# A change to a kernel

A Trainium2 kernel in raw Bass. Each change is traced through the code before it is run; then its result is given, and at the end why.

## The kernel

This version passes the check below. Parts that the changes do not touch are left out, as marked.

~~~python
import concourse.bass as bass
from concourse import mybir
from contextlib import ExitStack
import itertools
ALU = mybir.AluOpType
ACT = mybir.ActivationFunctionType
AX = mybir.AxisListType
F32 = mybir.dt.float32
F32R = mybir.dt.float32r
BF16 = mybir.dt.bfloat16
I32 = mybir.dt.int32
P = 128
TOK = 4096
D = 256
KD = D // P
TILE = 512
SUB = TILE // P
TILES = TOK // TILE
E = 16
TOP_K = 4
# ... lines 21 to 41 left out
HEADS = 16
HD = D // HEADS
SEQ = 1024
BATCH = TOK // SEQ
QT = SEQ // P
VW = 32
BIG = -1e30
QUAD = P // VW
QUADS = HEADS // QUAD
SPLIT = 3
# ... lines 52 to 66 left out
def load_rows_y(pool, u, y_sb, y_used, y_loaded, y_dram):
# ... lines 68 to 70 left out
    rows = y_dram[u * P * TOP_K:(u + 1) * P * TOP_K, :].rearrange("(p k) d -> p k d", k=TOP_K)
    pool.dma_start(y_sb[:, r, :, :], rows).then_inc(y_loaded[r], 16)
def add_pair(dve, u, xs, y_sb, y_loaded, cw_at, add_step, y_used):
# ... lines 74 to 76 left out
    for k in range(TOP_K):
        for s in range(2):
# ... lines 79 to 81 left out
            last = dve.scalar_tensor_tensor(out=row, in0=y_sb[:, (u + s) % ring, k, :], scalar=cw_at[:, u + s, k:k + 1], in1=row,
                                            op0=ALU.mult, op1=ALU.add)
            last.then_inc(add_step if k < TOP_K - 1 else y_used, 1)
def project_phase(nc, name, before, x_in, w_qkv, b_qkv, q_dram, k_dram, v_sb, stack0, first_loaded, consts, combine=None, lookup=None):
# ... lines 86 to 92 stand in the diff
        def sb(n, shape, dt=F32):
            return ctx.enter_context(nc.sbuf_tensor(f"{name}_{n}", shape, dt))
        def ps(n, shape, dt=F32):
            return ctx.enter_context(nc.psum_tensor(f"{name}_{n}", shape, dt))
        used = PhaseSemaphores(nc)
        def sem(n):
            return used.new(f"{name}_{n}")
# ... lines 100 to 108 left out
        rstd = sb("rstd", [P, 2, SUB])
        shift = sb("shift", [P, 2, SUB])
# ... lines 111 to 117 stand in the diff
            bv_parts = sb("bv_parts", [1, 2, D], F32R)
            ones = sb("ones", [1, P], F32R)
            bv_hi_ready = sem("bv_hi_ready")
# ... lines 121 to 127 stand in the diff
        w_hi_ready = sem("w_hi_ready")
        w_ready = sem("w_ready")
        ones_ready = sem("ones_ready")
# ... lines 131 to 142 left out
        rest_ready = sem("rest_ready")
        second_ready = sem("second_ready")
        parts_ready = sem("parts_ready")
        qk_stored = [sem("qk_stored0"), sem("qk_stored1")]
        v_full = sem("v_full")
        v_ready = sem("v_ready")
        if combine:
# ... lines 150 to 152 left out
            y_used = sem("y_used")
            add_step = sem("add_step")
# ... lines 155 to 161 stand in the diff
            TAIL = INTER - (CHUNKS - 1) * P
            WIDE = CHUNKS * 3 * D
# ... lines 164 to 184 stand in the diff
            found_ready = sem("found_ready")
            found_stored = [sem("found_stored0"), sem("found_stored1")]
        x_in_v = x_in.rearrange("(t s p) d -> t p s d", p=P, s=SUB)
        v_v = v_sb[:, :].rearrange("p (b h k w) -> p b h k w", b=BATCH, h=HEADS, k=QT)
        def x_complete(engine, t):
            engine.wait_ge(x_loaded[t % RX], 16 * (t // RX + 1))
# ... lines 191 to 197 stand in the diff
            return w[:, n, :, :].rearrange("p k (m d h) -> p (k m) d h", d=HD, h=HEADS // KD) if n < 2 else w[:, n, :, :]
        def by_dim(w, n):
            return w[:, n, :, :].rearrange("p k (m h d) -> p (k m) d h", d=HD, h=HEADS // KD) if n < 2 else w[:, n, :, :]
        with nc.Block() as block:
            @block.sync
            def _(sp):
# ... lines 204 to 209 left out
                def load_idx(c):
                    slot = idx_int[:, idx_slot(c), :]
# ... lines 212 to 219 stand in the diff
                        sp.dma_start(slot[:, 2 * D:3 * D], idx[2][c * P:(c + 1) * P, :]).then_inc(loaded, 16)
                    else:
                        sp.wait_ge(idx_padded, 1)
                        for m in range(2):
# ... lines 224 to 235 stand in the diff
                for t in range(1, RX):
                    load_x(t)
                if biased:
                    for n in range(2):
                        for m in range(KD):
                            some = b_qkv[n][m * P:(m + 1) * P].rearrange("(h d) -> d h", d=HD)
                            sp.dma_start(b_col[:, 2 * n + m:2 * n + m + 1], some, allow_slow_non_contiguous=True).then_inc(b_loaded, 16)
# ... lines 243 to 250 stand in the diff
                        x_complete(sp, t)
                        sp.dma_start(x_out_v[t, :, :, :], x_sb[:, t % RX, :, :]).then_inc(x_stored[t % RX], 16)
                    if lookup:
# ... lines 254 to 258 left out
                    for m in range(4):
                        dram = (q_dram, k_dram)[m // 2]
                        sp.wait_ge(parts_ready, t * 4 + m + 1)
                        sp.dma_start(dram[t // 2, m % KD, :, :, (t % 2) * TILE:(t % 2 + 1) * TILE].rearrange("l r t -> r l t"),
# ... lines 263 to 268 stand in the diff
                    for r in range(2):
                        sp.wait_ge(found_stored[r], 16 * len(range(r, PIECES, 2)))
# ... lines 271 to 276 left out
            def _(pool):
                def rstd_of(n):
# ... lines 279 to 285 left out
                    pool.wait_ge(rstd_ready, n + 1)
                    pool.wait_ge(minus_ready, n + 1)
# ... lines 288 to 306 stand in the diff
                    for n, (a, b) in enumerate(pairs):
                        last = pe.matmul(out, a, b, start=(n == 0), stop=(n == len(pairs) - 1))
                    return last
                def x_turn(n, kd):
                    use = KD * n + kd
                    pe.wait_ge(xn_ready, n + 1)
                    if use >= TB:
                        pe.wait_ge(t_free, use - TB + 1)
# ... lines 315 to 317 left out
                def project(t, m):
                    if t:
                        pe.wait_ge(rest_ready, (t - 1) * 4 + m + 1)
                    n, cols = m // 2, slice((m % 2) * P, (m % 2 + 1) * P)
                    pairs = []
                    for kd in range(KD):
                        pairs += [(w_hi[:, n, kd, cols], xT_hi[:, t % 2, kd, :]), (w_hi[:, n, kd, cols], xT_lo[:, t % 2, kd, :]),
# ... lines 325 to 332 stand in the diff
                        for kd in range(KD):
                            pairs += [(xT_hi[:, t % 2, kd, toks], w_hi[:, 2, kd, :]), (xT_hi[:, t % 2, kd, toks], w_lo[:, 2, kd, :]),
# ... lines 335 to 365 stand in the diff
                for t in range(TILES):
                    pe.wait_ge(t_free, KD * t + KD)
# ... lines 368 to 383 left out
            def _(act):
                def copy_part(out, m, ps_):
                    if biased:
                        return act.activation(out, ps_, ACT.Identity, bias=b_col[:, m:m + 1])
                    return act.activation(out, ps_, ACT.Copy)
                def first(t, m):
                    act.wait_ge(qk_full, 4 * t + m + 1)
                    if t >= 2:
                        act.wait_ge(qk_stored[t % 2], 64 * (t // 2))
# ... lines 393 to 404 stand in the diff
                    if n >= 2:
# ... lines 406 to 410 left out
                def x_hi(n, kd):
# ... lines 412 to 473 stand in the diff
                    dve.wait_ge(x_loaded[t % RX], 16 * (t // RX + 1))
                    add_pair(dve, t * SUB + 2 * pair, x_sb[:, t % RX, 2 * pair:2 * pair + 2, :], y_sb, y_loaded, cw_at, add_step, y_used)
                def find_moments(n):
# ... lines 477 to 487 left out
                    dve.tensor_scalar(minus[:, :], moments[:, :, 0], -1.0, None, ALU.mult).then_inc(minus_ready, 1)
                def x_lo(n, kd):
                    dve.wait_ge(xh_ready, KD * n + kd + 1)
                    dve.tensor_tensor(xT_lo[:, n % 2, kd, :], t_ps[:, (KD * n + kd) % TB, :], xT_hi[:, n % 2, kd, :].bitcast(F32),
# ... lines 492 to 523 stand in the diff
                        dve.wait_ge(lut_step, 2 * l - 1)
                        dve.tensor_tensor(lut_rest[:, l - 1, :], lut_rest[:, l - 2, :] if l > 1 else lut_row[:, :], lut_part[:, l - 1, :],
                                          ALU.subtract).then_inc(lut_step, 1)
# ... lines 527 to 596 stand in the diff
TURN_AFTER = 2
STEPS = [(half, j) for half in range(2) for j in range((half + 1) * SUB)]
def step_queries(half, j):
    first = max(half * TILE, j * P)
# ... lines 601 to 606 left out
    last = [0] * banks
# ... lines 608 to 631 left out
def load_stack(sp, n, q_dram, k_dram, q_to, k_to, loaded):
    b, quad = divmod(n, QUADS)
    q_v, k_v = (x[b, quad // 2, :, :, :].rearrange("l (d q h) t -> (l d) q (h t)", d=HD, h=QUAD)[:, quad % 2, :] for x in (q_dram, k_dram))
    for at, ql, kl, count in STACK:
        to = slice(at * HD, (at + count) * HD)
        sp.dma_start(q_to[to, :, :], q_v[ql * HD:(ql + count) * HD, :]).then_inc(loaded, 16)
        sp.dma_start(k_to[to, :, :], k_v[kl * HD:(kl + count) * HD, :]).then_inc(loaded, 16)
def heads_phase(nc, name, before, q_dram, k_dram, v_sb, stack0, first_loaded, o_dram, inv_dram, x_in, x_out, w_o, b_o, consts):
    ident, identb = consts["ident"], consts["identb"]
    R = 3
    NQ = BATCH * QUADS
    UNITS = QUAD * QT
    PIECES = QUAD * len(STEPS)
# ... lines 645 to 647 left out
    DEPTH = 6 * HD
    ROWS = DEPTH + SPLIT
# ... lines 650 to 654 left out
    biased = b_o is not None
# ... lines 656 to 669 left out
    with ExitStack() as ctx:
        def sb(n, shape, dt=F32):
            return ctx.enter_context(nc.sbuf_tensor(f"{name}_{n}", shape, dt))
        def ps(n, shape, dt=F32):
            return ctx.enter_context(nc.psum_tensor(f"{name}_{n}", shape, dt))
        used = PhaseSemaphores(nc)
        def sem(n):
            return used.new(f"{name}_{n}")
# ... lines 678 to 705 left out
        ones_ready = sem("ones_ready")
# ... lines 707 to 711 left out
        parts_ready = sem("parts_ready")
# ... lines 713 to 730 left out
        own_ready = sem("own_ready")
# ... lines 732 to 898 left out
                def normalise(t, kd):
                    pool.wait_ge(rows_loaded[t % RS][kd], 16 * (t // RS + 1))
                    pool.wait_ge(inv_loaded[t % RB][kd], 16 * (t // RB + 1))
                    rows = rows_of(t)[:, kd, :]
                    pool.tensor_tensor(rows, rows, inv_all[:, t % RB, kd, :], ALU.mult).then_inc(early_ready, 1)
# ... lines 904 to 1064 left out
                def normalise(t, kd):
                    dve.wait_ge(rows_loaded[t % RS][kd], 16 * (t // RS + 1))
                    dve.wait_ge(inv_loaded[t % RB][kd], 16 * (t // RB + 1))
                    rows = rows_of(t)[:, kd, :]
                    dve.tensor_tensor(rows, rows, inv_all[:, t % RB, kd, :], ALU.mult).then_inc(late_ready, 1)
# ... lines 1070 to 1152 left out
    def sb(n, shape, dt=F32):
        return ctx.enter_context(nc.sbuf_tensor(n, shape, dt))
    ident = sb("ident", [P, P])
    identb = sb("identb", [P, P], BF16)
# ... lines 1157 to 1174 left out
    ident, eps, neg_half = consts["ident"], consts["eps"], consts["neg_half"]
# ... lines 1176 to 1189 left out
        def sb(n, shape, dt=F32):
            return ctx.enter_context(nc.sbuf_tensor(f"{name}_{n}", shape, dt))
        def ps(n, shape, dt=F32):
            return ctx.enter_context(nc.psum_tensor(f"{name}_{n}", shape, dt))
        used = PhaseSemaphores(nc)
        def sem(n):
            return used.new(f"{name}_{n}")
# ... lines 1197 to 1207 left out
        gate = sb("gate", [P, 2, TILE])
# ... lines 1209 to 1232 left out
        ones = sb("ones", [P, P], BF16)
# ... lines 1234 to 1385 left out
                def rstd_of(n):
                    pool.wait_ge(moments_done, n + 1)
                    pool.tensor_tensor(var_eps[:, :], moments[:, :, 1], eps[:, :], ALU.add).then_inc(var_done, 1)
                    pool.wait_ge(var_done, n + 1)
                    pool.tensor_tensor(rstd[:, :], var_eps[:, :], neg_half[:, :], ALU.pow).then_inc(rstd_ready, 1)
# ... lines 1391 to 1433 left out
                def chain(out, pairs, start, stop):
                    for n, (a, b) in enumerate(pairs):
                        last = pe.matmul(out, a, b, start=(start and n == 0), stop=(stop and n == len(pairs) - 1))
                    return last
# ... lines 1438 to 1531 left out
                def x_hi(n, kd):
                    act.wait_ge(t_full, TURN["x", n, kd] + 1)
                    act.activation(xT_hi[:, n % 2, kd, :], t_ps[:, :], ACT.Copy).then_inc(xh_ready, 1)
# ... lines 1535 to 1591 left out
                def x_lo(n, kd):
                    dve.wait_ge(xh_ready, KD * n + kd + 1)
                    dve.tensor_tensor(xT_lo[:, n % 2, kd, :], t_ps[:, :], xT_hi[:, n % 2, kd, :].bitcast(F32), ALU.subtract)\
                       .then_inc(t_free, 1)
# ... lines 1596 to 1794 left out
    ident = consts["ident"]
# ... lines 1796 to 1799 left out
    RI = 2 * AHEAD
    PE_ENGINE, SP_ENGINE, ACT_ENGINE = mybir.EngineType.PE, mybir.EngineType.SP, mybir.EngineType.Activation
    with ExitStack() as ctx:
        def sb(n, shape, dt=F32):
            return ctx.enter_context(nc.sbuf_tensor(f"{name}_{n}", shape, dt))
        def ps(n, shape, dt=F32):
            return ctx.enter_context(nc.psum_tensor(f"{name}_{n}", shape, dt))
        used = PhaseSemaphores(nc)
        def sem(n):
            return used.new(f"{name}_{n}")
# ... lines 1810 to 1812 left out
        gate = sb("gate", [P, 2, P])
# ... lines 1814 to 1913 left out
                def x_hi(s):
                    act.wait_ge(x_full, s + 1)
                    if s >= RH:
                        act.wait_ge(gu_full, s - RH + 1)
                    act.activation(xT_hi[:, s % RH, :, :].rearrange("p k t -> p (k t)"), xT_ps[:, s % 2, 0:D], ACT.Copy).then_inc(xh_ready, 1)
# ... lines 1919 to 1950 left out
                def x_lo(s):
                    dve.wait_ge(xh_ready, s + 1)
                    dve.tensor_tensor(xT_lo[:, s % RH, :, :].rearrange("p k t -> p (k t)"), xT_ps[:, s % 2, 0:D],
                                      xT_hi[:, s % RH, :, :].rearrange("p k t -> p (k t)").bitcast(F32), ALU.subtract).then_inc(xl_ready, 1)
# ... lines 1955 to 1985 left out
def lut_phase(nc, name, before, x_in, x_out, w_dram, inter, consts, combine=None):
    ident, eps, neg_half = consts["ident"], consts["eps"], consts["neg_half"]
    NC = -(-inter // P)
    FULL = NC - 1
    HALF = P // 2
# ... lines 1991 to 1997 left out
    with ExitStack() as ctx:
        def sb(n, shape, dt=F32):
            return ctx.enter_context(nc.sbuf_tensor(f"{name}_{n}", shape, dt))
        def ps(n, shape, dt=F32):
            return ctx.enter_context(nc.psum_tensor(f"{name}_{n}", shape, dt))
        used = PhaseSemaphores(nc)
        def sem(n):
            return used.new(f"{name}_{n}")
# ... lines 2006 to 2018 left out
        gate = sb("gate", [P, 2, TILE])
# ... lines 2020 to 2061 left out
        with nc.Block() as block:
# ... lines 2063 to 2096 left out
                def gather(u):
                    load_rows_y(pool, u, y_sb, y_used, y_loaded, y_dram)
# ... lines 2099 to 2108 left out
                def chain(out, pairs, start, stop):
                    for n, (a, b) in enumerate(pairs):
                        last = pe.matmul(out, a, b, start=(start and n == 0), stop=(stop and n == len(pairs) - 1))
                    return last
# ... lines 2113 to 2176 left out
            def _(act):
# ... lines 2178 to 2185 left out
                def x_hi(n, kd):
                    act.wait_ge(t_full, TURN["x", n, kd] + 1)
                    act.activation(xT_hi[:, n % 2, kd, :], t_ps[:, :], ACT.Copy).then_inc(xh_ready, 1)
# ... lines 2189 to 2204 left out
                def split_hi(c):
                    act.wait_ge(raw_loaded[c], 16)
                    act.activation(w_hi[:, c, :], w_raw[:, c, :], ACT.Copy).then_inc(w_hi_ready, 1)
# ... lines 2208 to 2229 left out
            def _(dve):
                def combine_rows(t, pair):
                    dve.wait_ge(x_loaded[t % RX], 16 * (t // RX + 1))
                    add_pair(dve, t * SUB + 2 * pair, x_sb[:, t % RX, 2 * pair:2 * pair + 2, :], y_sb, y_loaded, cw_at, add_step, y_used)
                def find_moments(n):
# ... lines 2235 to 2247 left out
                    dve.tensor_scalar(minus[:, :], moments[:, :, 0], -1.0, None, ALU.mult).then_inc(minus_ready, 1)
                def x_lo(n, kd):
                    dve.wait_ge(xh_ready, KD * n + kd + 1)
                    dve.tensor_tensor(xT_lo[:, n % 2, kd, :], t_ps[:, :], xT_hi[:, n % 2, kd, :].bitcast(F32), ALU.subtract)\
                       .then_inc(t_free, 1)
                def product(g):
# ... lines 2254 to 2260 left out
                    up = u_ps[:, g % 2, :] if c < FULL else g_ps[lower, g % 2, :]
                    dve.scalar_tensor_tensor(out=hid[rows, g % 2, :], in0=gate[rows, g % 2, :], scalar=GAIN, in1=up,
                                             op0=ALU.mult, op1=ALU.mult).then_inc(hid_ready, 1)
                def hidden_lo(g):
                    rows = rows_of(g % NC)
# ... lines 2266 to 2277 left out
                def split_lo(c):
                    dve.wait_ge(w_hi_ready, c + 1)
                    dve.tensor_tensor(w_lo[:, c, :], w_raw[:, c, :], w_hi[:, c, :].bitcast(F32), ALU.subtract).then_inc(w_ready, 1)
# ... lines 2281 to 2313 left out
def attention_phase(nc, name, before, x_in, x_out, q_dram, k_dram, o_dram, inv_dram, w_qkv, b_qkv, w_o, b_o, consts, combine=None, lookup=None):
    with ExitStack() as ctx:
        v_sb = ctx.enter_context(nc.sbuf_tensor(f"{name}_v_sb", [P, BATCH * HEADS * QT * VW], F32))
# ... lines 2317 to 2322 left out
def macaron(nc, t, out):
    def dram(name, shape, dt=F32):
        return nc.dram_tensor(name, shape, dt, kind="Internal").ap()
    INTER = t["L1_ffn_gate_idx"].shape[1]
    CHUNKS = -(-INTER // P)
    x1, x2, x4, x5 = (dram(f"x{n}", [TOK, D]) for n in (1, 2, 4, 5))
    x_mid = dram("x_mid", [TOK, D])
    q_dram = dram("q_dram", [BATCH, KD, SPLIT, P, SEQ], BF16)
    k_dram = dram("k_dram", [BATCH, KD, SPLIT, P, SEQ], BF16)
# ... lines 2332 to 2343 stand in the diff
        rows_at = ctx.enter_context(nc.sbuf_tensor("rows_at", [P, TILES * SUB, TOP_K], I32))
        cw_at = ctx.enter_context(nc.sbuf_tensor("cw_at", [P, TILES * SUB, TOP_K], F32))
        consts = make_constants(nc, ctx)
        before = PhaseSemaphores(nc)
# ... lines 2348 to 2373 left out
    for entry in _INS:
# ... lines 2375 to 2387 left out
~~~

## The check

Each version is built for the chip and then run in the instruction-level simulator with its race detector on. The run must end, and the outputs must be finite and agree with the reference within bounds. A version can fail by a data race, a semaphore race, a deadlock, NaN or inf, wrong values, a read of memory that it has not written, or a refusal by the build. The simulator fills memory that was never written with NaN and refuses most reads of bytes that still belong to an earlier tile.

## Change 1, to the kernel above

~~~diff
--- before.py
+++ after.py
@@ -86,7 +86,8 @@
     ident, eps, neg_half, identb = consts["ident"], consts["eps"], consts["neg_half"], consts["identb"]
     biased = b_qkv is not None
     RX = 3
-    TB = 1 if lookup else 2
+    TB, VB = (1, 1) if lookup else (2, 2)
+    RR = 4 if lookup else 2
     FIRST_STACK = TILES - 1 if combine else 4
     NQ = 4 * TILES
     with ExitStack() as ctx:
@@ -111,7 +112,7 @@
         xT_hi = sb("xT_hi", [P, 2, KD, TILE], F32R)
         xT_lo = sb("xT_lo", [P, 2, KD, TILE], F32R)
         parts = sb("parts", [P, 2, 4, SPLIT, TILE], BF16)
-        rest = sb("rest", [P, 2, TILE])
+        rest = sb("rest", [P, RR, TILE])
         if biased:
             b_col = sb("b_col", [P, 4])
             bv_row = sb("bv_row", [1, D])
@@ -121,7 +122,7 @@
             bv_ready = sem("bv_ready")
         t_ps = ps("t_ps", [P, TB, TILE])
         qk_ps = ps("qk_ps", [P, 4, TILE])
-        v_ps = ps("v_ps", [P, 2, 2, D])
+        v_ps = ps("v_ps", [P, VB, 2, D])
         x_loaded = [sem(f"x_loaded{r}") for r in range(RX)]
         w_loaded = sem("w_loaded")
         b_loaded = sem("b_loaded")
@@ -155,7 +156,7 @@
             x_stored = [sem(f"x_stored{r}") for r in range(RX)]
             x_out_v = x_out.rearrange("(t s p) d -> t p s d", p=P, s=SUB)
         if lookup:
-            lut, idx, w_dram = lookup
+            lut, idx, w_dram, idx_dram = lookup
             LUT = lut.shape[0]
             INTER = idx[0].shape[1]
             CHUNKS = -(-INTER // P)
@@ -164,21 +165,41 @@
             PIECES = WIDE // TILE
             NM = 8
             HALF = P // 2
-            assert TAIL <= HALF and WIDE % TILE == 0
+            SETS = 4
+            ROWS = P // SETS
+            HIGH = LUT // SETS
+            FOUND = SPLIT * ROWS
+            UNITS = SETS * PIECES
+            RI, RC = 3, 2
+            assert TAIL <= HALF and WIDE % TILE == 0 and LUT % SETS == 0
             lut_row = sb("lut_row", [P, LUT])
             lut_part = sb("lut_part", [P, SPLIT, LUT], BF16)
             lut_rest = sb("lut_rest", [P, 2, LUT])
-            diag = sb("diag", [P, LUT, SPLIT, P], BF16)
-            idx_int = sb("idx_int", [P, 2, 3 * D], I32)
-            idx_b = sb("idx_b", [P, WIDE], BF16)
+            own_row = sb("own_row", [P, ROWS])
+            own_part = sb("own_part", [P, HIGH, SPLIT], BF16)
+            pick = sb("pick", [P, HIGH, SPLIT, ROWS], BF16)
+            join = sb("join", [P, SETS, P], BF16)
+            entry = sb("entry", [P, HIGH])
+            idx_int = sb("idx_int", [P, RI, 3 * D], I32)
+            idx_b = sb("idx_b", [P, 2, 3 * D], BF16)
+            copies = sb("copies", [P, RC, SETS, TILE], BF16)
+            picked = sb("picked", [P, 2, TILE], BF16)
             mask = sb("mask", [P, NM, TILE], BF16)
             found = sb("found", [P, 2, TILE])
             w_ps = ps("w_ps", [P, TILE])
+            p_ps = ps("p_ps", [P, TILE])
             lut_loaded = sem("lut_loaded")
             lut_step = sem("lut_step")
-            diag_ready = sem("diag_ready")
+            entry_ready = sem("entry_ready")
+            join_zeroed = sem("join_zeroed")
+            own_ready = sem("own_ready")
+            pick_ready = sem("pick_ready")
             idx_padded = sem("idx_padded")
-            idx_loaded = [sem(f"idx_loaded{r}") for r in range(2)]
+            idx_loaded = [sem(f"idx_loaded{r}") for r in range(RI)]
+            idx_stored = sem("idx_stored")
+            copies_loaded = [sem(f"copies_loaded{r}") for r in range(RC)]
+            picked_ready = sem("picked_ready")
+            joined = sem("joined")
             idx_ready = sem("idx_ready")
             mask_ready = sem("mask_ready")
             mask_used = sem("mask_used")
@@ -191,7 +212,7 @@
             if combine:
                 engine.wait_ge(y_used, SUB * (t + 1))
         def idx_slot(c):
-            return 1 if c == CHUNKS - 1 else 0
+            return RI - 1 if c == CHUNKS - 1 else c % (RI - 1)
         def part_at(l, m):
             return l if m < KD else SPLIT - 1 - l
         def in_order(w, n):
@@ -212,8 +233,8 @@
                     loaded = idx_loaded[idx_slot(c)]
                     gate_up = slot[:, 0:2 * D].rearrange("p (m k h) -> p m k h", m=2, k=KD)
                     if c < CHUNKS - 1:
-                        if c >= 1:
-                            sp.wait_ge(idx_ready, c)
+                        if c >= RI - 1:
+                            sp.wait_ge(idx_ready, c - RI + 2)
                         for m in range(2):
                             sp.dma_start(gate_up[:, m, :, :], idx[m].rearrange("(k p) h -> p k h", p=P)[:, :, c * P:(c + 1) * P])\
                                 .then_inc(loaded, 16)
@@ -224,12 +245,25 @@
                             sp.dma_start(gate_up[:, 0, :, m * HALF:m * HALF + TAIL],
                                          idx[m].rearrange("(k p) h -> p k h", p=P)[:, :, c * P:INTER]).then_inc(loaded, 16)
                         sp.dma_start(slot[HALF:HALF + TAIL, 2 * D:3 * D], idx[2][c * P:INTER, :]).then_inc(loaded, 16)
+                def store_idx(c):
+                    sp.wait_ge(idx_ready, c + 1)
+                    sp.dma_start(idx_dram[:, c * 3 * D:(c + 1) * 3 * D], idx_b[:, c % 2, :]).then_inc(idx_stored, 16)
+                def load_copies(piece):
+                    if piece >= PIECES:
+                        return
+                    sp.wait_ge(idx_stored, 16 * -(-(piece + 1) * TILE // (3 * D)))
+                    if piece >= RC:
+                        sp.wait_ge(mask_ready, LUT * (piece - RC + 1))
+                    rows = idx_dram[:, piece * TILE:(piece + 1) * TILE].rearrange("(q r) c -> r q c", r=ROWS)
+                    for b in range(SETS):
+                        sp.dma_start(copies[b * ROWS:(b + 1) * ROWS, piece % RC, :, :], rows).then_inc(copies_loaded[piece % RC], 16)
                 def store_found(piece):
                     sp.wait_ge(found_ready, piece + 1)
                     sp.dma_start(w_dram[:, piece * TILE:(piece + 1) * TILE], found[:, piece % 2, :]).then_inc(found_stored[piece % 2], 16)
                 if lookup:
                     sp.dma_start(lut_row[:, :], lut.rearrange("(a n) -> a n", a=1).to_broadcast([P, LUT])).then_inc(lut_loaded, 16)
                     load_idx(0)
+                    load_idx(1)
                 load_x(0)
                 for n, w in enumerate(w_qkv):
                     sp.dma_start(w_raw[:, n, :, :], w.rearrange("(k p) o -> p k o", p=P)).then_inc(w_loaded, 16)
@@ -243,8 +277,16 @@
                     sp.dma_start(bv_row[:, :], b_qkv[2].rearrange("(a d) -> a d", a=1)).then_inc(b_loaded, 16)
                 if lookup:
                     load_idx(CHUNKS - 1)
-                    for c in range(1, CHUNKS - 1):
+                    store_idx(0)
+                    load_copies(0)
+                    load_idx(2)
+                    store_idx(1)
+                    load_copies(1)
+                    for c in range(3, CHUNKS - 1):
                         load_idx(c)
+                        store_idx(c - 1)
+                    for c in range(CHUNKS - 2, CHUNKS):
+                        store_idx(c)
                 before.clear(sp)
                 for t in range(TILES):
                     if combine:
@@ -263,6 +305,8 @@
                                      parts[:, t % 2, m, :, :]).then_inc(qk_stored[t % 2], 16)
                         if m == 0 and t + RX < TILES:
                             load_x(t + RX)
+                        if lookup and m == 0:
+                            load_copies(t + 2)
                 if lookup:
                     for piece in range(TILES, PIECES):
                         store_found(piece)
@@ -288,19 +332,43 @@
                     pool.tensor_tensor(shift[:, b, :], minus[:, :], rstd[:, b, :], ALU.mult).then_inc(shift_ready, 1)
                 def gather(u):
                     load_rows_y(pool, u, y_sb, y_used, y_loaded, y_dram)
-                pads = v_sb[:, :].rearrange("p (n w) -> p n w", w=VW)
+                def third(t, m):
+                    pool.wait_ge(second_ready, 4 * t + m + 1)
+                    pool.tensor_tensor(parts[:, t % 2, m, part_at(2, m), :], rest[:, m % RR, :], parts[:, t % 2, m, part_at(1, m), :], ALU.subtract)\
+                        .then_inc(parts_ready, 1)
+                def make_pads():
+                    pads = v_sb[:, :].rearrange("p (n w) -> p n w", w=VW)
+                    pool.memset(pads[:, :, HD:VW], 0.0).then_inc(ones_ready, 1)
+                    pool.wait_ge(ones_ready, 1)
+                    pool.memset(pads[:, :, HD], 1.0).then_inc(ones_ready, 1)
+                    pool.wait_ge(ones_ready, 2)
                 if combine:
                     for u in range(SUB):
                         gather(u)
+                if lookup:
+                    pool.memset(join[:, :, :], 0.0).then_inc(join_zeroed, 1)
+                    rstd_of(0)
+                    for s in range(SUB):
+                        gather(SUB + s)
+                    for t in range(TILES):
+                        third(t, 0)
+                        if t + 1 < TILES:
+                            rstd_of(t + 1)
+                        third(t, 1)
+                        if t + 2 < TILES:
+                            for s in range(SUB):
+                                gather((t + 2) * SUB + s)
+                        third(t, 2)
+                        third(t, 3)
+                        if t == 2:
+                            make_pads()
+                    return
                 for t in range(TILES):
                     rstd_of(t)
                     if combine and t + 1 < TILES:
                         for s in range(SUB):
                             gather((t + 1) * SUB + s)
-                pool.memset(pads[:, :, HD:VW], 0.0).then_inc(ones_ready, 1)
-                pool.wait_ge(ones_ready, 1)
-                pool.memset(pads[:, :, HD], 1.0).then_inc(ones_ready, 1)
-                pool.wait_ge(ones_ready, 2)
+                make_pads()
             @block.tensor
             def _(pe):
                 def chain(out, pairs):
@@ -325,8 +393,9 @@
                                   (w_lo[:, n, kd, cols], xT_hi[:, t % 2, kd, :])]
                     chain(qk_ps[:, m, :], pairs).then_inc(qk_full, 1)
                 def values(t, half):
-                    if t:
-                        pe.wait_ge(v_ready, (t - 1) * 2 + half + 1)
+                    use = 2 * t + half
+                    if use >= VB:
+                        pe.wait_ge(v_ready, use - VB + 1)
                     for s in range(2):
                         toks = slice((2 * half + s) * P, (2 * half + s + 1) * P)
                         pairs = []
@@ -335,31 +404,37 @@
                                       (xT_lo[:, t % 2, kd, toks], w_hi[:, 2, kd, :])]
                         if biased:
                             pairs += [(ones[:, :], bv_parts[:, 0, :]), (ones[:, :], bv_parts[:, 1, :])]
-                        last = chain(v_ps[:, half, s, :], pairs)
+                        last = chain(v_ps[:, half % VB, s, :], pairs)
                     last.then_inc(v_full, 1)
-                def look_up(piece, quarter):
-                    for k in range(quarter * LUT // 4, (quarter + 1) * LUT // 4):
-                        n = piece * LUT + k
-                        if k == 0 and piece:
-                            pe.wait_ge(found_ready, piece)
-                        pe.wait_ge(mask_ready, n + 1)
-                        for l in range(SPLIT):
-                            last = pe.matmul(w_ps[:, :], diag[:, k, l, :], mask[:, n % NM, :],
-                                             start=(k == 0 and l == 0), stop=(k == LUT - 1 and l == SPLIT - 1))
-                        last.then_inc(mask_used, 1)
+                def join_up(u):
+                    piece, q = divmod(u, SETS)
+                    pe.wait_ge(picked_ready, u + 1)
+                    if q == 0 and piece:
+                        pe.wait_ge(found_ready, piece)
+                    pe.matmul(w_ps[:, :], join[0:FOUND, q, :], picked[0:FOUND, u % 2, :], start=(q == 0), stop=(q == SETS - 1))\
+                      .then_inc(joined, 1)
+                def look_up(u):
+                    if u:
+                        join_up(u - 1)
+                    if u < UNITS:
+                        for a in range(HIGH):
+                            n = u * HIGH + a
+                            pe.wait_ge(mask_ready, n + 1)
+                            pe.matmul(p_ps[0:FOUND, :], pick[:, a, :, :].rearrange("p l r -> p (l r)"), mask[:, n % NM, :],
+                                      start=(a == 0), stop=(a == HIGH - 1)).then_inc(mask_used, 1)
                 def some_lookup(t, quarter):
-                    if lookup and t + 2 < PIECES:
-                        look_up(t + 2, quarter)
+                    if lookup and (t + 2) * SETS + quarter <= UNITS:
+                        look_up((t + 2) * SETS + quarter)
                 if lookup:
-                    pe.wait_ge(diag_ready, LUT // 4)
-                    for quarter in range(4):
-                        look_up(0, quarter)
-                    for quarter in range(3):
-                        look_up(1, quarter)
+                    pe.wait_ge(pick_ready, 2)
+                    for u in range(SETS + 2):
+                        look_up(u)
                 x_turn(0, 0)
                 if lookup:
-                    look_up(1, 3)
+                    look_up(SETS + 2)
                 x_turn(0, 1)
+                if lookup:
+                    look_up(SETS + 3)
                 pe.wait_ge(w_ready, 3)
                 if biased:
                     pe.wait_ge(bv_ready, 1)
@@ -393,12 +468,12 @@
                     copy_part(parts[:, t % 2, m, part_at(0, m), :], m, qk_ps[:, m, :]).then_inc(first_ready, 1)
                 def second(t, m):
                     act.wait_ge(rest_ready, 4 * t + m + 1)
-                    act.activation(parts[:, t % 2, m, part_at(1, m), :], rest[:, m % 2, :], ACT.Copy).then_inc(second_ready, 1)
+                    act.activation(parts[:, t % 2, m, part_at(1, m), :], rest[:, m % RR, :], ACT.Copy).then_inc(second_ready, 1)
                 def copy_values(t, half):
                     act.wait_ge(v_full, t * 2 + half + 1)
                     for s in range(2):
                         last = act.activation(v_v[:, t // 2, :, (t % 2) * SUB + 2 * half + s, 0:HD],
-                                              v_ps[:, half, s, :].rearrange("p (h d) -> p h d", h=HEADS), ACT.Copy)
+                                              v_ps[:, half % VB, s, :].rearrange("p (h d) -> p h d", h=HEADS), ACT.Copy)
                     last.then_inc(v_ready, 1)
                 def normalise(n):
                     act.wait_ge(shift_ready, n + 1)
@@ -412,62 +487,90 @@
                     act.wait_ge(t_full, KD * n + kd + 1)
                     act.activation(xT_hi[:, n % 2, kd, :], t_ps[:, (KD * n + kd) % TB, :], ACT.Copy).then_inc(xh_ready, 1)
                 def read_idx(c):
-                    act.wait_ge(idx_loaded[idx_slot(c)], 48 if c == CHUNKS - 1 else 48 * (c + 1))
-                    act.activation(idx_b[:, c * 3 * D:(c + 1) * 3 * D], idx_int[:, idx_slot(c), :], ACT.Copy).then_inc(idx_ready, 1)
+                    act.wait_ge(idx_loaded[idx_slot(c)], 48 if c == CHUNKS - 1 else 48 * (c // (RI - 1) + 1))
+                    if c >= 2:
+                        act.wait_ge(idx_stored, 16 * (c - 1))
+                    act.activation(idx_b[:, c % 2, :], idx_int[:, idx_slot(c), :], ACT.Copy).then_inc(idx_ready, 1)
+                def copy_picked(u):
+                    if u and u % SETS == 0:
+                        copy_found(u // SETS - 1)
+                    if u < UNITS:
+                        act.wait_ge(mask_used, HIGH * (u + 1))
+                        if u >= 2:
+                            act.wait_ge(joined, u - 1)
+                        act.activation(picked[0:FOUND, u % 2, :], p_ps[0:FOUND, :], ACT.Copy).then_inc(picked_ready, 1)
+                def some_picked(t, quarter):
+                    if lookup and (t + 2) * SETS + quarter <= UNITS:
+                        copy_picked((t + 2) * SETS + quarter)
                 def copy_found(piece):
-                    act.wait_ge(mask_used, (piece + 1) * LUT)
+                    act.wait_ge(joined, (piece + 1) * SETS)
                     if piece >= 2:
                         act.wait_ge(found_stored[piece % 2], 16 * (piece // 2))
                     act.activation(found[:, piece % 2, :], w_ps[:, :], ACT.Copy).then_inc(found_ready, 1)
                 if lookup:
                     read_idx(0)
+                    read_idx(1)
                 for n in range(3):
                     act.wait_ge(w_loaded, 48)
                     act.activation(in_order(w_hi, n), by_dim(w_raw, n), ACT.Copy).then_inc(w_hi_ready, 1)
-                if lookup:
-                    read_idx(1)
                 if biased:
                     act.wait_ge(b_loaded, 80)
                     act.activation(bv_parts[:, 0, :], bv_row[:, :], ACT.Copy).then_inc(bv_hi_ready, 1)
                 if lookup:
-                    copy_found(0)
-                    read_idx(2)
+                    for c in range(2, CHUNKS):
+                        read_idx(c)
+                    for u in range(SETS):
+                        copy_picked(u)
                 normalise(0)
+                if lookup:
+                    for u in range(SETS, SETS + 2):
+                        copy_picked(u)
                 x_hi(0, 0)
+                if lookup:
+                    copy_picked(SETS + 2)
                 x_hi(0, 1)
                 if lookup:
-                    copy_found(1)
-                    for c in range(3, CHUNKS):
-                        read_idx(c)
+                    copy_picked(SETS + 3)
                 if not combine:
                     normalise(1)
                 for t in range(TILES):
-                    if combine and t + 1 < TILES:
-                        normalise(t + 1)
+                    if combine:
+                        first(t, 0)
+                        first(t, 1)
+                        second(t, 0)
+                        first(t, 2)
+                        copy_values(t, 0)
+                        first(t, 3)
+                        copy_values(t, 1)
+                        second(t, 1)
+                        if t + 1 < TILES:
+                            normalise(t + 1)
+                        some_picked(t, 0)
+                        second(t, 2)
+                        some_picked(t, 1)
+                        second(t, 3)
+                        if t + 1 < TILES:
+                            x_hi(t + 1, 0)
+                            some_picked(t, 2)
+                            x_hi(t + 1, 1)
+                            some_picked(t, 3)
+                        continue
                     first(t, 0)
                     first(t, 1)
                     second(t, 0)
-                    if not combine and t + 1 < TILES:
+                    if t + 1 < TILES:
                         x_hi(t + 1, 0)
                     first(t, 2)
                     second(t, 1)
-                    if not combine and t + 1 < TILES:
+                    if t + 1 < TILES:
                         x_hi(t + 1, 1)
                     first(t, 3)
-                    if combine and t + 1 < TILES:
-                        x_hi(t + 1, 0)
                     second(t, 2)
                     second(t, 3)
                     for half in range(2):
                         copy_values(t, half)
-                        if not combine and half == 0 and t + 2 < TILES:
+                        if half == 0 and t + 2 < TILES:
                             normalise(t + 2)
-                    if not combine:
-                        continue
-                    if t + 1 < TILES:
-                        x_hi(t + 1, 1)
-                    if lookup and t + 2 < PIECES:
-                        copy_found(t + 2)
             @block.vector
             def _(dve):
                 def combine_rows(t, pair):
@@ -492,32 +595,43 @@
                                       ALU.subtract).then_inc(t_free, 1)
                 def take_first(t, m):
                     dve.wait_ge(first_ready, 4 * t + m + 1)
-                    if 4 * t + m >= 2:
-                        dve.wait_ge(parts_ready, 4 * t + m - 1)
+                    if 4 * t + m >= RR:
+                        dve.wait_ge(parts_ready, 4 * t + m - RR + 1)
                     one = parts[:, t % 2, m, part_at(0, m), :]
                     if biased:
-                        dve.scalar_tensor_tensor(out=rest[:, m % 2, :], in0=qk_ps[:, m, :], scalar=b_col[:, m:m + 1], in1=one,
+                        dve.scalar_tensor_tensor(out=rest[:, m % RR, :], in0=qk_ps[:, m, :], scalar=b_col[:, m:m + 1], in1=one,
                                                  op0=ALU.add, op1=ALU.subtract).then_inc(rest_ready, 1)
                     else:
-                        dve.tensor_tensor(rest[:, m % 2, :], qk_ps[:, m, :], one, ALU.subtract).then_inc(rest_ready, 1)
+                        dve.tensor_tensor(rest[:, m % RR, :], qk_ps[:, m, :], one, ALU.subtract).then_inc(rest_ready, 1)
                 def third(t, m):
                     dve.wait_ge(second_ready, 4 * t + m + 1)
-                    dve.tensor_tensor(parts[:, t % 2, m, part_at(2, m), :], rest[:, m % 2, :], parts[:, t % 2, m, part_at(1, m), :], ALU.subtract)\
+                    dve.tensor_tensor(parts[:, t % 2, m, part_at(2, m), :], rest[:, m % RR, :], parts[:, t % 2, m, part_at(1, m), :], ALU.subtract)\
                        .then_inc(parts_ready, 1)
-                def masks(piece, quarter):
-                    for k in range(quarter * LUT // 4, (quarter + 1) * LUT // 4):
-                        n = piece * LUT + k
-                        if k == 0:
-                            dve.wait_ge(idx_ready, -(-(piece + 1) * TILE // (3 * D)))
+                def masks(u):
+                    piece, q = divmod(u, SETS)
+                    if q == 0:
+                        dve.wait_ge(copies_loaded[piece % RC], 16 * SETS * (piece // RC + 1))
+                    for a in range(HIGH):
+                        n = u * HIGH + a
                         if n >= NM:
                             dve.wait_ge(mask_used, n - NM + 1)
-                        dve.tensor_scalar(mask[:, n % NM, :], idx_b[:, piece * TILE:(piece + 1) * TILE], float(k), None, ALU.is_equal)\
+                        dve.tensor_scalar(mask[:, n % NM, :], copies[:, piece % RC, q, :], entry[:, a:a + 1], None, ALU.is_equal)\
                            .then_inc(mask_ready, 1)
                 def some_masks(t, quarter):
                     if lookup and t + 2 < PIECES:
-                        masks(t + 2, quarter)
-                if lookup:
-                    dve.memset(idx_int[:, 1, :], -1).then_inc(idx_padded, 1)
+                        masks((t + 2) * SETS + quarter)
+                def make_picks():
+                    dve.memset(idx_int[:, RI - 1, :], -1).then_inc(idx_padded, 1)
+                    for b in range(SETS):
+                        for a in range(HIGH):
+                            last = dve.memset(entry[b * ROWS:(b + 1) * ROWS, a:a + 1], float(SETS * a + b))
+                    last.then_inc(entry_ready, 1)
+                    dve.tensor_reduce(own_row[:, :], ident[:, :].rearrange("p (b r) -> p r b", r=ROWS), AX.X, ALU.max).then_inc(own_ready, 1)
+                    dve.wait_ge(own_ready, 1)
+                    dve.wait_ge(join_zeroed, 1)
+                    for q in range(SETS):
+                        last = dve.tensor_copy(join[:, q, q * ROWS:(q + 1) * ROWS], own_row[:, :])
+                    last.then_inc(pick_ready, 1)
                     dve.wait_ge(lut_loaded, 16)
                     dve.tensor_copy(lut_part[:, 0, :], lut_row[:, :]).then_inc(lut_step, 1)
                     for l in range(1, SPLIT):
@@ -527,70 +641,82 @@
                         dve.wait_ge(lut_step, 2 * l)
                         dve.tensor_copy(lut_part[:, l, :], lut_rest[:, l - 1, :]).then_inc(lut_step, 1)
                     dve.wait_ge(lut_step, 2 * SPLIT - 1)
-                    for k in range(0, LUT, 4):
-                        wide = [P, 4, SPLIT, P]
-                        dve.tensor_tensor(diag[:, k:k + 4, :, :], identb[:, :].unsqueeze(1).unsqueeze(1).to_broadcast(wide),
-                                          lut_part[:, :, k:k + 4].rearrange("p l k -> p k l").unsqueeze(3).to_broadcast(wide),
-                                          ALU.mult).then_inc(diag_ready, 1)
+                    for b in range(SETS):
+                        own = slice(b * ROWS, (b + 1) * ROWS)
+                        last = dve.tensor_copy(own_part[own, :, :], lut_part[own, :, :].rearrange("p l (a b) -> p a l b", b=SETS)[:, :, :, b])
+                    last.then_inc(lut_step, 1)
+                    dve.wait_ge(lut_step, 2 * SPLIT)
+                    wide = [P, HIGH * SPLIT, ROWS]
+                    dve.tensor_tensor(pick[:, :, :, :].rearrange("p a l r -> p (a l) r"), own_row[:, :].unsqueeze(1).to_broadcast(wide),
+                                      own_part[:, :, :].rearrange("p a l -> p (a l)").unsqueeze(2).to_broadcast(wide), ALU.mult).then_inc(pick_ready, 1)
+                    dve.wait_ge(entry_ready, 1)
+                def split_bias():
+                    dve.memset(ones[:, :].bitcast(F32), 1.0)
+                    dve.wait_ge(bv_hi_ready, 1)
+                    dve.tensor_tensor(bv_parts[:, 1, :], bv_row[:, :], bv_parts[:, 0, :].bitcast(F32), ALU.subtract)\
+                       .then_inc(bv_ready, 1)
+                if lookup:
+                    make_picks()
                 if not combine:
                     find_moments(0)
-                if lookup:
-                    masks(0, 0)
-                    masks(0, 1)
                 for n in range(3):
                     dve.wait_ge(w_hi_ready, n + 1)
                     dve.tensor_tensor(in_order(w_lo, n), by_dim(w_raw, n), in_order(w_hi, n).bitcast(F32), ALU.subtract)\
                         .then_inc(w_ready, 1)
+                if biased:
+                    split_bias()
                 if lookup:
-                    masks(0, 2)
-                    masks(0, 3)
+                    masks(0)
+                    masks(1)
                 if combine:
                     combine_rows(0, 0)
                 if lookup:
-                    masks(1, 0)
-                    masks(1, 1)
+                    masks(2)
+                    masks(3)
                 if combine:
                     combine_rows(0, 1)
                     find_moments(0)
                 if lookup:
-                    masks(1, 2)
-                    masks(1, 3)
-                if biased:
-                    dve.memset(ones[:, :].bitcast(F32), 1.0)
-                    dve.wait_ge(bv_hi_ready, 1)
-                    dve.tensor_tensor(bv_parts[:, 1, :], bv_row[:, :], bv_parts[:, 0, :].bitcast(F32), ALU.subtract)\
-                       .then_inc(bv_ready, 1)
+                    for q in range(SETS):
+                        masks(SETS + q)
                 x_lo(0, 0)
                 x_lo(0, 1)
                 if not combine:
                     find_moments(1)
                 for t in range(TILES):
-                    if combine and t + 1 < TILES:
-                        combine_rows(t + 1, 0)
+                    if combine:
+                        if t + 1 < TILES:
+                            combine_rows(t + 1, 0)
+                        take_first(t, 0)
+                        if t + 1 < TILES:
+                            combine_rows(t + 1, 1)
+                            find_moments(t + 1)
+                        take_first(t, 1)
                         some_masks(t, 0)
+                        take_first(t, 2)
                         some_masks(t, 1)
-                        combine_rows(t + 1, 1)
-                        find_moments(t + 1)
+                        take_first(t, 3)
+                        some_masks(t, 2)
+                        if t + 1 < TILES:
+                            x_lo(t + 1, 0)
+                        some_masks(t, 3)
+                        if t + 1 < TILES:
+                            x_lo(t + 1, 1)
+                        continue
                     take_first(t, 0)
                     take_first(t, 1)
                     third(t, 0)
-                    if not combine and t + 1 < TILES:
+                    if t + 1 < TILES:
                         x_lo(t + 1, 0)
                     take_first(t, 2)
                     third(t, 1)
-                    if not combine and t + 1 < TILES:
+                    if t + 1 < TILES:
                         x_lo(t + 1, 1)
                     take_first(t, 3)
-                    some_masks(t, 2)
-                    some_masks(t, 3)
-                    if combine and t + 1 < TILES:
-                        x_lo(t + 1, 0)
                     third(t, 2)
-                    if not combine and t + 2 < TILES:
+                    if t + 2 < TILES:
                         find_moments(t + 2)
                     third(t, 3)
-                    if combine and t + 1 < TILES:
-                        x_lo(t + 1, 1)
         before.give_way(used)
 QUERY_ORDER = (5, 4, 1, 2, 7, 6, 0, 3)
 LEAD = 9
@@ -2332,12 +2458,13 @@
     o_dram = dram("o_dram", [BATCH, QUADS, P, SEQ])
     inv_dram = dram("inv_dram", [TILES, HEADS, TILE])
     w_dram = dram("w_dram", [P, CHUNKS * 3 * D])
+    idx_dram = dram("idx_dram", [P, CHUNKS * 3 * D], BF16)
     xs_dram = dram("xs_dram", [SPARE + E * P, DX])
     y_dram = dram("y_dram", [ROWS_Y + 2 * E * P, D])
     slot_dram = dram("slot_dram", [2, 256], I32)
     pad_dram = dram("pad_dram", [1, E], I32)
     moe = [t[f"L0_ffn_{w}"] for w in ("w_router", "we1", "we3", "we2", "ws1", "ws3", "ws2")]
-    lookup = (t["L1_ffn_lut"], [t[f"L1_ffn_{w}_idx"] for w in ("gate", "up", "down")], w_dram)
+    lookup = (t["L1_ffn_lut"], [t[f"L1_ffn_{w}_idx"] for w in ("gate", "up", "down")], w_dram, idx_dram)
     with ExitStack() as ctx:
         soft = [{n: [ctx.enter_context(nc.semaphore(f"moe{m}_{n}{r}")) for r in range(4)]
                  for n in ("scattered", "y_stored", "y_loaded")} for m in range(2)]
~~~

### Trace

1. The diff in order.
   - Ring sizes: VB becomes 1 and RR 4 for lookup; `rest` and `v_ps` follow.
   - `idx_dram` is added. `diag` is replaced by `own_row`, `own_part`, `pick`, `join`, `entry`, `copies`, `picked` and `p_ps`. `idx_b` shrinks to two slots; `idx_int` grows to three.
   - New semaphores: `entry_ready`, `join_zeroed`, `own_ready`, `pick_ready`, a third `idx_loaded`, a single `idx_stored`, two `copies_loaded`, `picked_ready`, `joined`.
   - SP: `load_idx` wait, `store_idx`, `load_copies`, new order.
   - Pool: `third`, `make_pads`, memset of `join`, new tile order.
   - PE: `values`, `join_up`, `look_up`. ACT: `read_idx`, `copy_picked`, `copy_found`, new order. DVE: `masks(u)`, `make_picks`, new order.
   - `macaron`: the `idx_dram` tensor, bf16.

2. PSUM space with lookup: `t_ps` 1 bank, `qk_ps` 4, `v_ps` 2·256·4 = 2048 bytes, 1 bank, `w_ps` 1, `p_ps` 1. The total is 8 of 8. `values` use n waits `v_ready >= n - VB + 1`: use 1 waits 1, use 15 waits 15, so the single bank is released first. Closed. SBUF drops the large `diag`, so no sum is needed.

3. Is the two-stage lookup the same function? Partition b*32+r of `copies` holds row q*32+r of the indices, and `entry` column a there is 4a+b. `own_part` takes lut column (a b) for its own b. `own_row` is 1 where p%32 == r. The first product on rows l*32+r is the l-th bf16 part of the entry, one term nonzero, so the copy into bf16 `picked` is exact. `join[0:96, q, :]` sends row l*32+r to column q*32+r and adds the three parts in fp32. The four q groups form one accumulation group in `w_ps` with `start=(q == 0)`. Values hold for finite inputs; the padded -1 matches no entry.

4. Operands: the memsets on `entry` start at 0, 32, 64, 96. The `own_part` copies have input and output in the same quadrant. Pool `third` reads only SBUF `rest` and `parts`, so the Trainium skill's ban on GpSimd with PSUM is kept. `join` is zeroed by Pool and DVE waits `join_zeroed`; `pick_ready` 2 covers both writes before PE. Closed.

5. PE and ACT handshake. LUT and CHUNKS are not printed as numbers, so symbolic counts serve. `look_up(u)` first runs `join_up(u-1)`, which waits `picked_ready >= u`; that also releases `p_ps` for unit u. `picked` slot u%2 is reused after `joined >= u - 1`. `copy_found(piece)` waits `joined` (piece+1)*4, and the next piece's q = 0 matmul waits `found_ready >= piece + 1`. Closed in both directions.

6. Could the prologue deadlock? If LUT is 16, HIGH is 4 and the last mask of unit 7 waits `mask_used >= 24`, met by units 0 to 5, which PE runs before `x_turn(0, 0)`. `x_turn(0, 1)` needs `t_free` 1 from `x_lo(0, 0)`, issued after `masks(7)`. ACT gives units 4 and 5 after `normalise(0)`, unit 6 after `x_hi(0, 0)`. No cycle. The placing of `some_lookup` in PE's tile loop is left out.

7. `rest` ring: the take of index 4 waits `parts_ready >= 1`, so slot 0 has been read by Pool `third(0, 0)`. Closed by the RR form of the wait.

8. `idx_int` ring: load 2 waits `idx_ready >= 1`, load 3 waits 2, load 4 waits 3. `read_idx(2)` waits 96 on sem 0. The first 48 was consumed by `read_idx(0)` before load 2 could be issued, so 96 is unambiguous. The last chunk has its own slot and semaphore with 48. Closed.

9. `copies` ring: load of piece 2 waits `mask_ready >= LUT`, after all masks of piece 0, whose wait for 64 on `copies_loaded[0]` had passed. Piece 2 then waits 128. Two pieces are never in flight on one semaphore. Closed.

10. `idx_stored` is a single semaphore for every store. Question: can a wait below the total pass on another store's increments? Early stores: `store_idx(0)`, then `load_copies(0)` waits 16; `store_idx(1)`, then `load_copies(1)` waits -(-1024//768) = 2, so 32. Nothing else is in flight at either wait. Closed for stores 0 and 1.

11. The SP loop starts at c = 3. `load_idx(3)`, `store_idx(2)` waits `idx_ready >= 3` and issues; with further chunks, `load_idx(4)` waits 3, and `store_idx(3)` waits `idx_ready >= 4` and issues. ACT's `read_idx(3)` needs `idx_stored >= 32` and its load, nothing from store 2. Stores 2 and 3 can therefore be in flight together. Even for a smaller CHUNKS the closing loop `for c in range(CHUNKS - 2, CHUNKS)` issues the last stores with only `idx_ready` between them.

12. The next reader, `read_idx(4)`, waits `idx_stored >= 16 * 3 = 48`, meant as stores 0, 1 and 2, before it overwrites `idx_b` slot 0. With store 3 in flight, `idx_stored` taken alone can read 48 as 32 plus some increments of store 2 and some of store 3. The Trainium skill's DMA page says that completion is not FIFO per issuing engine and that two DMAs in flight on one semaphore can satisfy a wait early. So this count alone does not show that store 2 has stopped reading the slot.

13. A second place: `load_copies(3)` in tile 1 waits -(-2048//768) = 3, so 48, while all stores were issued before the tile loop. Its count alone likewise does not tell store 2 from stores 3 onward. No line on SP waits for each store separately. The old code kept indices in SBUF behind `idx_ready`, an in-order ACT count; rings such as `found_stored` and `qk_stored` use a semaphore per slot. `idx_stored` does not.

14. Weighing: values, banks, prologue and rings hold where printed. The fault is the shared `idx_stored`, first met at `read_idx(4)`, where different increments can reach the threshold. The overwrite of `idx_b` is the consequence, but the ambiguous wait comes first. The forecast is a semaphore race.

Verdict before the run: it fails with a semaphore race (chance of passing: 22 in 100).

### Result

The version failed with a semaphore race.

~~~text
SemaphoreRace: Activation (I-17596) waits for semaphore $243 attn0_proj_idx_stored >= 64, which can be met by SP (I-16212) (incremented it to 64) and also by SP (I-16214) (incremented it to 80): on hardware the wait may pass after either.
~~~

## Trying a fix

Steps 11 and 12 found it. The message names `read_idx(5)`: Activation's 64 is 16 * (5 - 1). SP's 64 belongs to store 3, its 80 to store 4, both in flight on `idx_stored`. Ordering each store after its predecessor's completion also covers `load_copies`, without another semaphore.

~~~diff
--- before.py
+++ after.py
@@ -248,4 +248,6 @@
                 def store_idx(c):
                     sp.wait_ge(idx_ready, c + 1)
+                    if c:
+                        sp.wait_ge(idx_stored, 16 * c)
                     sp.dma_start(idx_dram[:, c * 3 * D:(c + 1) * 3 * D], idx_b[:, c % 2, :]).then_inc(idx_stored, 16)
                 def load_copies(piece):
~~~

Store c now starts only after `idx_stored` has all 16 * c, so every uncounted increment follows those that a wait in `read_idx` or `load_copies` counted. The new wait needs only stores already issued, so it closes no cycle, and no semaphore or memory is added. What remains is a second fault behind the first, perhaps in the new tile order, whose PE part is left out. A pass is more likely than not. Chance of passing: 77 in 100.

The patched version passed the check.

The run confirms that with `sp.wait_ge(idx_stored, 16 * c)` the check passes; the patched version was not run on a chip. The patch cures the race but adds more order than needed: stores from different `idx_b` slots no longer overlap, and SP's next load is held behind that wait. A semaphore per slot, with `load_copies` counting each, would keep that overlap.

## Why change 1 failed

The rule comes from the Trainium skill's DMA page: two DMAs in flight on one semaphore can fill a count before the earlier one has landed. Before the change no such store existed: `idx_b` was `[P, WIDE]`, each chunk had its own columns, and only `idx_ready`, counted by one in-order engine, guarded them. By that page a chip could overwrite indices still being stored (not run).

The trace in hindsight. The forecast was right. Steps 11 and 12 decided it: stores gated only by `idx_ready`, and a wait below the total on their one semaphore.

Step 14 puts the first meeting at `read_idx(4)`, but the reported wait is the one in `read_idx(5)`. By the code stores 2 and 3 can be in flight together too, but `read_idx(4)` first waits for `load_idx(4)`, which SP issues behind store 2 on the same queue; the message does not show that pair.

Step 13's second place, `load_copies(3)` at 48, is unreported; in the patched version no store is issued before all earlier ones have landed. Step 2 skipped the SBUF sum because `diag` goes, but `rest`, `idx_int`, `copies`, `picked`, `pick` and `join` add bytes, so the drop of `diag` alone does not settle the fit; that both versions were built and run does. Step 6 took LUT as 16 and left PE's tile loop open. The pass of the patched version supports its finding of no deadlock in the simulator.

To carry over. When several DMAs raise one completion semaphore, check for each wait below the total that every increment it does not count is ordered after the wait, or after the increments it counts. If one is not, give each slot its own semaphore and issue the slot's next DMA only after its earlier one is known to be complete, or make each later DMA wait for the earlier ones on the shared semaphore, which gives up their overlap.
